# Node prologue: a sixth early edge group, a third staged chunk of node rows in the scan tables, and the row means moved to PSUM

A Trainium2 kernel in raw Bass, reviewed for correctness before it was run.

## The reference

~~~python
import numpy as np
import jax
import jax.numpy as jnp
def _softmax(x, axis=-1):
    return jax.nn.softmax(x, axis=axis)
def _gelu(x):
    return jax.nn.gelu(x, approximate=True)
def _silu(x):
    return jax.nn.silu(x)
def _sigmoid(x):
    return jax.nn.sigmoid(x)
def _layernorm(x, axis=-1, eps=1e-05):
    m = jnp.mean(x, axis=axis, keepdims=True)
    v = jnp.var(x, axis=axis, keepdims=True)
    return (x - m) / jnp.sqrt(v + eps)
def _scatter_add(tgt, idx, src, axis=0):
    return tgt.at[idx].add(src)
def _segment_sum(src, seg, n):
    return jax.ops.segment_sum(src, seg, n)
kernel_name = 'mk_gnn_preln_d1_gnn_r8_35f293'
def setup_inputs(seed: int=0):
    np.random.seed(seed)
    _w = jnp.asarray
    def _rec_inputs():
        import jax
        import jax.numpy as jnp
        _gk = jax.random.key(seed)
        x = -0.000202 + 1 * jax.random.normal(jax.random.fold_in(_gk, 1), (12500, 128), jnp.float32)
        _s = jax.random.randint(jax.random.fold_in(_gk, 2), (100000,), 0, 12500, jnp.int32)
        _d = jax.random.randint(jax.random.fold_in(_gk, 3), (100000,), 0, 12500, jnp.int32)
        _loop = jnp.arange(12500, dtype=jnp.int32)
        src = jnp.concatenate([_s, _d, _loop])
        dst = jnp.concatenate([_d, _s, _loop])
        _o = jnp.argsort(dst, stable=True)
        src = src[_o]
        dst = dst[_o]
        edge_attr_64 = 0.000155561 + 1.00019 * jax.random.normal(jax.random.fold_in(_gk, 11), (212500, 64), jnp.float32)
        return (x, src, dst, edge_attr_64)
    x, src, dst, edge_attr_64 = _rec_inputs()
    def _L0_gnn_setup():
        import jax, jax.numpy as jnp
        import numpy as np
        N_NODES, N_EDGES = (6250, 75000)
        NODE_DIM, EDGE_DIM = (128, 64)
        H, HD = (4, 32)
        key = jax.random.key(seed)
        k = jax.random.split(key, 6)
        node_features = jax.random.normal(k[0], (N_NODES, NODE_DIM), jnp.float32)
        edge_indices = jax.random.randint(k[1], (2, N_EDGES), 0, N_NODES, jnp.int32)
        edge_features = jax.random.normal(k[2], (N_EDGES, EDGE_DIM), jnp.float32)
        W_node = jax.random.normal(k[3], (H * HD, NODE_DIM), jnp.float32) / np.sqrt(NODE_DIM).astype(np.float32)
        W_edge = jax.random.normal(k[4], (H * HD, EDGE_DIM), jnp.float32) / np.sqrt(EDGE_DIM).astype(np.float32)
        a = jax.random.normal(k[5], (H, 3 * HD), jnp.float32)
        return {'node_features': node_features, 'edge_indices': edge_indices, 'edge_features': edge_features, 'W_node': W_node, 'W_edge': W_edge, 'a': a}
    _L0_gnn_all = _L0_gnn_setup()
    _L0_gnn_in = {k: v for k, v in _L0_gnn_all.items() if k in ('W_node', 'W_edge', 'a')}
    del _L0_gnn_all
    return {'x': x, 'src': src, 'dst': dst, 'edge_attr_64': edge_attr_64, 'L0_gnn_W_node': _L0_gnn_in['W_node'], 'L0_gnn_W_edge': _L0_gnn_in['W_edge'], 'L0_gnn_a': _L0_gnn_in['a']}
def reference(x, src, dst, edge_attr_64, L0_gnn_W_node, L0_gnn_W_edge, L0_gnn_a):
    import jax
    import jax.numpy as jnp
    def _L0_gnn_ref(node_features, edge_indices, edge_features, W_node, W_edge, a):
        import jax, jax.numpy as jnp
        import numpy as np
        N_NODES, N_EDGES = (6250, 75000)
        NODE_DIM, EDGE_DIM = (128, 64)
        H, HD = (4, 32)
        num_nodes = node_features.shape[0]
        num_edges = edge_indices.shape[1]
        h = (node_features @ W_node.T).reshape(num_nodes, H, HD)
        e = (edge_features @ W_edge.T).reshape(num_edges, H, HD)
        src, tgt = (edge_indices[0], edge_indices[1])
        h_src = h[src]
        h_tgt = h[tgt]
        att_in = jnp.concatenate([h_src, h_tgt, e], axis=-1)
        att = jnp.sum(att_in * a, axis=-1)
        att = jnp.where(att > 0, att, 0.2 * att)
        m = jnp.maximum(jax.ops.segment_max(att, tgt, num_segments=num_nodes), 0.0)
        ex = jnp.exp(att - m[tgt])
        ones = jnp.ones((num_edges,), node_features.dtype)
        deg = jax.ops.segment_sum(ones, tgt, num_segments=num_nodes)
        denom = jax.ops.segment_sum(ex, tgt, num_segments=num_nodes) + (num_edges - deg)[:, None] * jnp.exp(-m)
        w = ex / denom[tgt]
        h_prime = jax.ops.segment_sum(w[:, :, None] * h_src, tgt, num_segments=num_nodes)
        return h_prime.reshape(num_nodes, H * HD)
    edge_index = jnp.stack([src, dst])
    h = jnp.maximum(_layernorm(x, axis=-1), 0.0)
    x = x + _L0_gnn_ref(h, edge_index, edge_attr_64, L0_gnn_W_node, L0_gnn_W_edge, L0_gnn_a)
    return x
_drawn_inputs = setup_inputs
def setup_inputs(seed=0):
    import zlib
    import numpy as np
    out = dict(_drawn_inputs(seed))
    spreads = {}
    factors = {}
    for name, (base, spread) in spreads.items():
        noise = np.random.default_rng([zlib.crc32(name.encode()), seed]).standard_normal(out[name].shape)
        drawn = base * np.exp(spread * noise) if base else spread * noise
        out[name] = jnp.asarray(drawn.astype(out[name].dtype))
    for name, factor in factors.items():
        out[name] = (out[name] * factor).astype(out[name].dtype)
    return out
~~~

## The kernel before

This version passed the check below.

Parts that the change does not touch are left out, as marked.

~~~python
from contextlib import ExitStack
import concourse.bass as bass
from concourse import mybir
from concourse.alu_op_type import AluOpType as ALU
F32 = mybir.dt.float32
F32R = mybir.dt.float32r
BF16 = mybir.dt.bfloat16
I32 = mybir.dt.int32
U8 = mybir.dt.uint8
ACT = mybir.ActivationFunctionType
AX_X = mybir.AxisListType.X
P = 128
N_NODES, N_EDGES, DIM, EDIM = 12500, 212500, 128, 64
HEADS, HD = 4, 32
TILES = 8
GROUP = TILES * P
GPS = 4
SUPER = GPS * GROUP
SUPERS = -(-N_EDGES // SUPER)
GROUPS = SUPERS * GPS
RING = 4
SLOTS = RING * GPS
WINDOWS = -(-N_NODES // P)
SPARE = WINDOWS
STEPS = GROUPS + WINDOWS
PAIRS = STEPS // 2 + 1
ROW = DIM + HEADS
HV = HD + 1
DEG = HEADS * HV
MX = DEG + 1
VALS = MX + HEADS
ZROW = 2 * TILES * HEADS + 2 * TILES
PAIR = GPS // 2
LEAD = 3 * GPS
ZMAX, ZEND, ZDST = TILES * HEADS, 2 * TILES * HEADS, 2 * TILES * HEADS + TILES
CHUNK = 7
CHUNKS = WINDOWS // CHUNK
EARLY = GPS + 1
ALL_CHUNKS = CHUNKS + EARLY
STAGED = 2
LAST_TILES = -(-(N_EDGES - (GROUPS - 1) * GROUP) // P)
LAST_LANDED = (GPS - 1) * TILES + LAST_TILES
NEG = -3.0e38
EPS = 1e-5
SLOPE = 0.2
SCOL = 3 * P
S2W = 6 * HEADS
GH = GPS * HEADS
TERMS = 4
ZAT = 32
TROWS = GPS * TERMS + 2
LOW, HIGH = 15, 112
assert CHUNKS * CHUNK == WINDOWS and SUPERS % RING == 0 and 2 * PAIRS + 3 <= SCOL
def load(nc, e, numbers, largest, checked=False):
    _, got = nc.values_load_multi_w_load_instructions(
        numbers, engines=[e.engine],
        skip_runtime_bounds_check_because="the tables are clamped to these bounds")
    if checked:
        return [nc.s_assert_within(v, 0, most) for v, most in zip(got, largest)]
    return [nc.s_assert_within(v, 0, most, skip_runtime_bounds_check_because="clamped tables")
            for v, most in zip(got, largest)]
def walk(nc, e, bounds, b, pair, beside=((None, None),) * 4, pairs=None):
    lo, hi = pairs or load(nc, e, bounds[0:1, bass.ds(b, 2)], [PAIRS - 2, PAIRS], True)
# ... lines 64 to 66 left out
    with e.If(third < hi):
        with e.Fori(third, hi) as u:
            pair(u)
    return hi
def build(nc, x, x_rows, src_l, dst_l, dst_groups, dst_first, dst_last, edges, w_node, w_edge, a, out):
    table = nc.dram_tensor("h_table", (WINDOWS * P, ROW), F32, kind="Internal").ap()
    terms = nc.dram_tensor("dst_terms", (GROUPS, TERMS, GROUP), BF16, kind="Internal").ap()
    place_terms = nc.dram_tensor("place_terms", (TERMS + 2, P), BF16, kind="Internal").ap()
    resets = nc.dram_tensor("resets", (GROUPS, HEADS, 2, GROUP), BF16, kind="Internal").ap()
    with ExitStack() as ctx:
        def sb(name, shape, dt=F32):
            return ctx.enter_context(nc.sbuf_tensor(name, shape, dt))
        def psum(name, cols=512):
            return ctx.enter_context(nc.psum_tensor(name, [P, cols], F32))
        def sem(name):
            return ctx.enter_context(nc.semaphore(name))
        own = {}
        def own_sems(e, prefix, names):
            made = [sem(prefix + n) for n in names.split()]
            own.setdefault(e, []).extend(made)
            return made
        x_all = sb("x_all", [P, WINDOWS + 2, DIM])
        live = sb("live", [P, VALS])
        gath = sb("gath", [P, SLOTS, TILES * ROW])
        zz = sb("zz", [P, SLOTS, ZROW])
        onehot_mem = sb("onehot", [P, 2, TILES, P])
# ... lines 93 to 110 left out
        idx = sb("idx", [P, RING, GPS * TILES], I32)
        s2 = sb("s2", [P, WINDOWS + 2, 3 * HEADS], BF16)
        s2_live = sb("s2_live", [P, 6 * HEADS], BF16)
        tables = sb("tables", [P, 6, SCOL])
        base, in_next, in_this, keep, go_this, go_next = (tables[:, k, :] for k in range(6))
        dst_next = tables[:, :, :].rearrange("p k c -> p (k c)")[
            :, 0:GROUPS * TILES].rearrange("p (g t) -> p g t", t=TILES).bitcast(I32)
        dst_here = onehot_mem[:, :, :, :].rearrange("p b t j -> p (b t j)")[
# ... lines 119 to 135 left out
        ab = sb("ab", [P, 2, HEADS])
        step_cols = sb("step_cols", [P, 4 * 4])
        unseen = sb("unseen", [P, HEADS])
        others = sb("others", [P, 1])
        den = sb("den", [P, HEADS])
        w_cat = sb("w_cat", [P, DIM + 2 * HEADS])
        w_edge_bd = sb("w_edge_bd", [P, 2 * HEADS])
        eps = sb("eps", [P, 1])
        one = sb("one", [P, 1])
        wide = ROW + HEADS
        gath_flat = gath[:, :, :].rearrange("p s c -> p (s c)")
        bits = bits_mem[:, :, :, :].rearrange("p i t j -> p (i t j)").bitcast(F32)
        most = (CHUNKS - STAGED) * CHUNK
        rows_main = gath_flat[:, EARLY * TILES * ROW:][:, 0:most * wide].rearrange(
            "p (w c) -> p w c", c=wide)
        rows_tail = onehot_mem[:, :, :, :].rearrange("p b t j -> p (b t j)")[
            :, 0:STAGED * CHUNK * wide].rearrange("p (w c) -> p w c", c=wide)
        flat = vals_mem[:, :, :, :].rearrange("p b t c -> p (b t c)")
        hn = [flat[:, i * GROUP:(i + 1) * GROUP].rearrange("p (w d) -> p w d", d=DIM)
              for i in range(2)]
        hn_t = [ef[:, i, :].rearrange("p (w d) -> p w d", d=DIM) for i in range(2)]
        early = zz[:, :, :].rearrange("p s c -> p (s c)")
        stats = early[:, 0:WINDOWS * 6].rearrange("p (w c) -> p w c", c=6)
        twice_mean, var, gap, rstd = (early[:, (6 + i) * WINDOWS:(7 + i) * WINDOWS] for i in range(4))
        s2_keep = tables[:, :, :].rearrange("p k c -> p (k c)")[
            :, GROUPS * TILES:GROUPS * TILES + WINDOWS * HEADS].rearrange("p (w h) -> p w h", h=HEADS)
        zero_row = bits[:, 2 * GROUPS:3 * GROUPS]
        wn_sb = sb("wn_sb", [P, DIM])
        reset_mem = ef[:, :, :].rearrange("p g c -> p (g c)")[0:GROUPS // 2, :].bitcast(BF16)
        first_all, last_all = (reset_mem[:, k * 2 * GROUP:(k + 1) * 2 * GROUP].rearrange(
            "p (g e) -> p g e", e=GROUP) for k in range(2))
        dst_rows = rows_mem[0:GROUPS // 2, 0:2 * GROUP].bitcast(I32).rearrange(
            "p (g e) -> p g e", e=GROUP)
        dst_low = onehot_mem[0:GROUPS // 2, :, :, :].rearrange("p b t j -> p (b t j)").bitcast(
            I32).rearrange("p (g e) -> p g e", e=GROUP)
        terms_out = [gath[0:GROUPS // 2, (RING - 1) * GPS + k, 0:GROUP].bitcast(BF16).rearrange(
            "p (g e) -> p g e", e=GROUP) for k in range(TERMS)]
        place_high, place_low = (flag_mem[32:33, 1, (1 + k) * 2 * P:(2 + k) * 2 * P].bitcast(I32)
                                 for k in range(2))
# ... lines 175 to 183 left out
        o_row, g_row, w_row, sel_row, at_row = (
            flag_mem[at:at + 1, :, :].rearrange("p k c -> p (k c)").bitcast(I32)[
                :, k * SCOL:(k + 1) * SCOL]
            for at, k in ((32, 1), (64, 0), (64, 1), (96, 0), (96, 1)))
        bank_tz = psum("bank_tz", 2 * 512)
        bank_t, bank_z = bank_tz[:, 0:512], bank_tz[:, 512:1024]
        bank_w = [psum(f"bank_w{i}") for i in range(2)]
        bank_rn = psum("bank_rn", 2 * 512)
        bank_r, bank_n = bank_rn[:, 0:512], bank_rn[:, 512:1024]
        bank_p = psum("bank_p")
        bank_s = psum("bank_s")
        s2e = [bank_s[:, i * TILES * S2W:(i + 1) * TILES * S2W] for i in range(2)]
        half_p = [bank[:, 0:VALS] for bank in (bank_p, bank_w[1])]
        ex_p = [bank[:, 2 * P:2 * P + TILES * HEADS] for bank in (bank_p, bank_w[1])]
        ring_p = bank_w[0][:, 0:P].bitcast(BF16)
        normed = bank_w[0][:, P:2 * P]
        scaled_p = [bank[:, 2 * P + TILES * HEADS:][:, 0:DEG] for bank in (bank_p, bank_w[1])]
        z_edge = bank_r[:, 0:GPS * TILES * HEADS].rearrange(
            "p (g t h) -> p g t h", t=TILES, h=HEADS)
        z_back = bank_n[:, 0:TILES * GH]
        d_w, d_dst, d_last, d_store, d_ef, d_out, d_fill = (
            sem(n) for n in ("d_w", "d_dst", "d_last", "d_store", "d_ef", "d_out", "d_fill"))
        d_rows, d_flags, d_reset = sem("d_rows"), sem("d_flags"), sem("d_reset")
        d_terms_out, d_terms, d_place_out, d_place = (
            sem(n) for n in ("d_terms_out", "d_terms", "d_place_out", "d_place"))
        d_x = [sem(f"d_x{i}") for i in range(CHUNKS)]
        d_idx = [sem(f"d_idx{i}") for i in range(RING)]
        d_early = sem("d_early")
        d_gath = [sem(f"d_gath{i}") for i in range(RING)]
        n_pe = sem("n_pe")
        passed = sem("passed")
        gathered, = own_sems("SP", "", "gathered")
        n_const, = own_sems("Pool", "", "n_const")
        (n_flags, n_bits, n_place, n_set, n_stat, n_cen, n_wt, n_var, n_rstd, n_s2, z_cols_done, scan_f,
         scan_b, released) = own_sems(
            "DVE", "", "n_flags n_bits n_place n_set n_stat n_cen n_wt n_var n_rstd n_s2 z_cols_done scan_f "
            "scan_b released")
        n_sqrt, n_relu, n_arow, n_turned, n_last, n_terms, z_ready = own_sems(
            "ACT", "", "n_sqrt n_relu n_arow n_turned n_last n_terms z_ready")
        n_t, n_mm, r_full, e_mm, z_back_done = own_sems(
            "PE", "", "n_t n_mm r_full e_mm z_back_done")
        (s_s2, s_xy, s_lk, s_dd, s_mc, s_oh, s_v, s_mn, s_da, s_db, s_dg, s_am, s_tp,
         s_ac, s_dn, s_rc, s_no, s_ou) = own_sems(
# ... lines 227 to 230 left out
        N_CONST = 5
# ... lines 232 to 243 left out
        def row_bank(c, k):
            return ((bank_p, bank_r)[c % 2], bank_s, bank_n)[k]
        def width(c):
            return CHUNK if c < CHUNKS else TILES
        def rows_before(c):
            return c * CHUNK if c < CHUNKS else WINDOWS + (c - CHUNKS) * TILES
        def places(c):
            at = c * CHUNK if c < CHUNKS else (c - CHUNKS) * TILES
            return slice(at, at + width(c))
        def pair_places(k):
            return slice(places(2 * k).start, places(min(2 * k + 1, ALL_CHUNKS - 1)).stop)
        def ends_pair(c):
            return c % 2 == 1 or c == ALL_CHUNKS - 1
        def node_rows(c):
            if c < CHUNKS:
                return x_all[:, c * CHUNK:(c + 1) * CHUNK, :]
            return gath[:, c - CHUNKS, :].rearrange("p (t c) -> p t c", c=ROW)[:, :, 0:DIM]
        def made_rows(c, k):
            if c < CHUNKS - STAGED:
                return rows_main[:, c * CHUNK + k, :]
            if c < CHUNKS:
                return rows_tail[:, c * CHUNK + k - most, :]
            return gath[:, c - CHUNKS, k * ROW:(k + 1) * ROW]
        @block.sync
        def _(e):
            def load_resets(b):
                e.dma_start(flag_rows[:, :, :], resets[bass.ds(b * GPS, GPS), :, :, :].rearrange(
                    "g h k e -> (g h) k e")).then_inc(d_reset, 16)
            def load_terms(b, q):
                e.dma_start(terms_sb[0:GPS * TERMS, q * GROUP:(q + 1) * GROUP],
                            terms[bass.ds(b * GPS, GPS), :, :].rearrange("g k e -> (g k) e")
                            ).then_inc(d_terms, 16)
            e.dma_start(idx[:, 0, :], src_l[:, 0, :]).then_inc(d_idx[0], 16)
            for c in range(CHUNKS):
                e.dma_start(x_all[:, c * CHUNK:(c + 1) * CHUNK, :], x[:, c * CHUNK:(c + 1) * CHUNK, :]
                            ).then_inc(d_x[c], 16)
                if c == 0:
                    start(e, "SP")
            for q in range(1, RING):
                e.dma_start(idx[:, q, :], src_l[:, q, :]).then_inc(d_idx[q], 16)
            def store_rows(c, rows):
                wait(e, n_arow, c * CHUNK + CHUNK)
                e.dma_start(table[bass.ds(c * (CHUNK * P), CHUNK * P), :].rearrange(
                    "(w p) d -> p w d", p=P), rows).then_inc(d_store, 16)
            with e.Fori(0, CHUNKS - STAGED) as c:
                store_rows(c, rows_main[:, bass.ds(c * CHUNK, CHUNK), 0:ROW])
            for c in range(STAGED - 1):
                store_rows(CHUNKS - STAGED + c, rows_tail[:, c * CHUNK:(c + 1) * CHUNK, 0:ROW])
            at = (CHUNKS - 1) * CHUNK
            for first, stop in ((0, 3), (3, 5), (5, CHUNK)):
                wait(e, n_arow, at + stop)
                e.dma_start(table[(at + first) * P:(at + stop) * P, :].rearrange(
                    "(w p) d -> p w d", p=P), rows_tail[:, at + first - most:at + stop - most, 0:ROW]
                    ).then_inc(d_store, 16)
            e.wait_ge(d_store, 16 * (CHUNKS + 2))
            wait(e, n_s2, 2)
            e.dma_start(dst_rows, dst_groups).then_inc(d_rows, 16)
            e.dma_start(dst_next, dst_l[:, 1, :, :]).then_inc(d_dst, 16)
            e.dma_start(dst_here, dst_l[:, 0, :, :]).then_inc(d_dst, 16)
            wait(e, n_place, 2)
            e.dma_start(place_terms.rearrange("(o k) c -> o k c", o=1), place_row
                        ).then_inc(d_place_out, 16)
            for c in range(CHUNKS):
                e.dma_start(out[:, c * CHUNK:(c + 1) * CHUNK, :], x_all[:, c * CHUNK:(c + 1) * CHUNK, :]
                            ).then_inc(d_fill, 16)
            e.wait_ge(d_place_out, 16)
            for g in range(GPS):
                e.dma_start(place_sb[g * TERMS:(g + 1) * TERMS, g * P:(g + 1) * P],
                            place_terms[0:TERMS, :]).then_inc(d_place, 16)
            e.dma_start(place_sb[GPS * TERMS:TROWS, :].rearrange("k (g c) -> k g c", c=P),
                        place_terms[TERMS:TERMS + 2, :].rearrange("k (g c) -> k g c", g=1)
# ... lines 315 to 332 left out
            def landed(b, i, q, last_turn):
                n = LAST_LANDED if last_turn and q == RING - 1 else GPS * TILES
                less = (EARLY - GPS) * TILES if q == 1 else 0
                e.wait_ge(d_gath[q], i * (GPS * TILES * 16) + (n - less) * 16)
                e.sem_inc(gathered, 1)
# ... lines 338 to 388 left out
            u_end = nc.s_assert_within(
                walk(nc, e, bounds, SUPERS - 1, pair, (None,) * 4), 0, PAIRS - 1,
                skip_runtime_bounds_check_because="clamped tables")
            pair(u_end)
            e.wait_ge(d_out, e.snap(u_end * 32 + 64, min_val=64, max_val=32 * PAIRS + 64))
            settle(e)
        @block.gpsimd
        def _(e):
            start(e, "Pool")
            e.memset(x_all[:, WINDOWS:, :], 0.0).then_inc(n_const, 1)
            e.iota(ring[:, :], [[0, 2], [1, P]], base=0, channel_multiplier=0,
                   allow_small_or_imprecise_dtypes=True).then_inc(n_const, 1)
# ... lines 401 to 407 left out
            e.affine_select(out=ident[:, :], in_=ident[:, :], compare_op=ALU.not_equal, fill=1.0,
                            base=0, pattern=[[-1, P]], channel_multiplier=1).then_inc(n_pe, 1)
            e.wait_ge(d_idx[0], 16)
            for g in range(GPS):
                for t in range(TILES):
                    e.indirect_dma_start(
                        gath[:, g, t * ROW:t * ROW + DIM], None, x_rows,
                        bass.IndirectOffsetOnAxis(idx[:, 0, g * TILES + t:g * TILES + t + 1], 0)
                    ).then_inc(d_gath[0], 16)
            e.wait_ge(d_idx[1], 16)
            for g in range(EARLY - GPS):
                for t in range(TILES):
                    e.indirect_dma_start(
                        gath[:, GPS + g, t * ROW:t * ROW + DIM], None, x_rows,
                        bass.IndirectOffsetOnAxis(idx[:, 1, g * TILES + t:g * TILES + t + 1], 0)
                    ).then_inc(d_early, 16)
            e.wait_ge(d_store, 16 * (CHUNKS + 2))
            wait(e, n_s2, 2)
            def gathers(i, q, last_turn, first=0):
                wait(e, released, i * RING + q)
                e.wait_ge(d_idx[q], i * 16 + 16)
                settle(e)
                for g in range(first, GPS):
                    ahead = (i * RING + q) * GPS + g
                    if g and not (isinstance(i, int) and i == 0):
                        wait(e, s_b, ahead - LEAD)
                        settle(e)
                    last = last_turn and q == RING - 1 and g == GPS - 1
                    for t in range(LAST_TILES if last else TILES):
                        if t == TILES // 2 and not (isinstance(i, int) and i == 0):
                            wait(e, s_a, ahead - LEAD + 2)
                            settle(e)
                        e.indirect_dma_start(
                            gath[:, q * GPS + g, t * ROW:(t + 1) * ROW], None, table,
                            bass.IndirectOffsetOnAxis(
                                idx[:, q, g * TILES + t:g * TILES + t + 1], 0)
                        ).then_inc(d_gath[q], 16)
            for q in range(1, RING):
                if q == RING - 1:
                    e.wait_ge(d_terms_out, 16 * TERMS)
                gathers(0, q, False, EARLY - GPS if q == 1 else 0)
            with e.Fori(1, SUPERS // RING - 1) as i:
                for q in range(RING):
# ... lines 451 to 454 left out
        def _(e):
            start(e, "DVE")
            done = [0]
            def chain(ins):
                done[0] += 1
                ins.then_inc(n_set, 1)
                wait(e, n_set, done[0])
            e.sem_inc(released, 2)
            chain(e.memset(eps[:, :], 4.0 * EPS))
            chain(e.memset(one[:, :], 1.0))
            def statistics(c):
                ws = places(c)
                if c < CHUNKS:
                    e.wait_ge(d_x[c], 16)
                elif c == CHUNKS:
                    e.wait_ge(d_gath[0], GPS * TILES * 16)
                elif c == CHUNKS + GPS:
                    e.wait_ge(d_early, (EARLY - GPS) * TILES * 16)
                for k in range(width(c)):
                    e.bn_stats(stats[:, ws.start + k, :], node_rows(c)[:, k, :]).then_inc(n_stat, 1)
                e.wait_ge(n_stat, rows_before(c) + width(c) + 1)
                chain(e.tensor_tensor(twice_mean[:, ws], stats[:, ws, 1], stats[:, ws, 4], ALU.add))
            def centre(c):
                if c > 1:
                    e.wait_ge(n_t, 2 * c - 1)
                e.scalar_tensor_tensor(
                    out=hn[c % 2][:, 0:width(c), :], in0=node_rows(c), scalar=2.0,
                    in1=twice_mean[:, places(c)].rearrange("p (w o) -> p w o", o=1).to_broadcast(
                        [P, width(c), DIM]), op0=ALU.mult, op1=ALU.subtract).then_inc(n_cen, 1)
            def variances(k):
                ws = pair_places(k)
                st = stats[:, ws, :]
                e.tensor_tensor(var[:, ws], st[:, :, 2], st[:, :, 5], ALU.add).then_inc(n_var, 1)
                chain(e.tensor_tensor(gap[:, ws], st[:, :, 1], st[:, :, 4], ALU.subtract))
                chain(e.scalar_tensor_tensor(out=gap[:, ws], in0=gap[:, ws], scalar=DIM / 4.0,
                                             in1=gap[:, ws], op0=ALU.mult, op1=ALU.mult))
                e.wait_ge(n_var, 2 * k + 2)
                e.tensor_tensor(var[:, ws], var[:, ws], gap[:, ws], ALU.add).then_inc(n_var, 1)
            def inverse_roots(k):
                ws = pair_places(k)
                e.wait_ge(n_sqrt, k + 3)
                e.reciprocal(rstd[:, ws], rstd[:, ws]).then_inc(n_rstd, 1)
            def weights_in():
                e.wait_ge(d_w, 16 * 3)
                chain(e.memset(a_blk[:, :], 0.0))
                for h in range(HEADS):
                    r = slice(h * HD, (h + 1) * HD)
                    e.tensor_copy(a_blk[r, h::HEADS], a_cols[r, :]).then_inc(n_wt, 1)
            def weights_out():
                e.wait_ge(n_pe, 5)
                chain(e.memset(w_edge_bd[:, :], 0.0))
                e.tensor_copy(w_cat[:, :], bank_p[:, 0:DIM + 2 * HEADS]).then_inc(n_wt, 1)
                for i in range(2):
                    r = slice(i * EDIM, (i + 1) * EDIM)
                    e.tensor_copy(w_edge_bd[r, i * HEADS:(i + 1) * HEADS],
                                  bank_n[r, 0:HEADS]).then_inc(n_wt, 1)
                e.memset(s2[:, WINDOWS:, :], 0.0).then_inc(n_wt, 1)
            def keep_s2():
                wait(e, n_arow, WINDOWS)
                e.tensor_copy(s2_keep[:, 0:most, :], rows_main[:, :, ROW:wide]).then_inc(n_s2, 1)
                e.tensor_copy(s2_keep[:, most:, :], rows_tail[:, :, ROW:wide]).then_inc(n_s2, 1)
            def place_row_terms():
                e.memset(place_sb, 0.0).then_inc(n_place, 1)
                chain(e.memset(place_row[:, 0:2, :], 1.0))
                wait(e, n_const, 2)
                chain(e.tensor_copy(place_high, ring[32:33, 0:P]))
                chain(e.tensor_single_scalar(place_low, place_high, LOW, op=ALU.bitwise_and))
                chain(e.tensor_single_scalar(place_high, place_high, HIGH, op=ALU.bitwise_and))
                for k, part in enumerate((place_high, place_low)):
                    times, square = place_row[:, 2 + k, :], place_row[:, TERMS + k, :]
                    chain(e.tensor_scalar(times, part, -2.0, None, ALU.mult))
                    ins = e.scalar_tensor_tensor(out=square, in0=times, scalar=0.25, in1=times,
                                                 op0=ALU.mult, op1=ALU.mult)
                    if k == 0:
                        chain(ins)
                ins.then_inc(n_place, 1)
# ... lines 531 to 534 left out
                if c > 2 and c % 2 == 0 and c != CHUNKS:
                    inverse_roots(c // 2 - 1)
                if ends_pair(c):
                    variances(c // 2)
                if c == 1:
                    weights_out()
                centre(c)
                if c == 0:
                    weights_in()
                if c == 1:
                    inverse_roots(0)
                if c == CHUNKS:
                    place_row_terms()
                    keep_s2()
            inverse_roots((ALL_CHUNKS - 1) // 2)
            wait(e, n_s2, 2)
            s2_part = [s2[:, 0:WINDOWS, i * HEADS:(i + 1) * HEADS] for i in range(3)]
            for i in range(3):
                chain(e.tensor_copy(s2_part[i], s2_keep))
                if i < 2:
                    chain(e.tensor_tensor(s2_keep, s2_keep, s2_part[i], ALU.subtract))
            wait(e, n_mm, 3 * ALL_CHUNKS)
            wait(e, n_turned, 3)
            inner = first_all[:, :, 1:GROUP]
            for bank, g, at, n in turned_rows:
                e.tensor_tensor(inner[:, g, at:at + n], bank[0:GROUPS // 2, 0:n],
                                dst_rows[:, g, at + 1:at + 1 + n], ALU.not_equal
                                ).then_inc(n_flags, 1)
            wait(e, n_flags, 3)
            e.tensor_scalar(inner, inner, NEG, None, ALU.mult).then_inc(n_flags, 1)
            e.memset(first_all[:, :, 0:1], NEG).then_inc(n_flags, 1)
# ... lines 566 to 585 left out
            chain(e.tensor_tensor(weight[:, 0:GROUPS - 1], first_f[:, 1:GROUPS],
                                  first_f[:, 0:GROUPS - 1], ALU.subtract))
            chain(e.memset(weight[:, GROUPS - 1:GROUPS], 2.0 * WINDOWS * P))
            chain(e.scalar_tensor_tensor(out=weight, in0=span_f, scalar=-float(P), in1=weight,
                                         op0=ALU.mult, op1=ALU.add))
            for i in range(3):
                at = slice(i, i + 1)
                chain(e.tensor_scalar(cmp_s, ends, step_id[:, at], None, ALU.is_le))
                chain(e.tensor_reduce(cnt[:, at], cmp_s, AX_X, ALU.add))
                chain(e.tensor_tensor(cmp_s, cmp_s, weight, ALU.mult))
                chain(e.tensor_reduce(b_col[:, at], cmp_s, AX_X, ALU.add))
            chain(e.scalar_tensor_tensor(out=b_col, in0=step_id, scalar=float(P), in1=b_col,
                                         op0=ALU.mult, op1=ALU.add))
# ... lines 599 to 624 left out
            def every(row, s):
                return row[:, s + 2:s + 2 * PAIRS + 1:2]
            for k, (row, s) in enumerate(((g_row, 2), (o_row, 2), (w_row, -2), (w_row, -1),
                                          (g_row, 3), (o_row, 3))):
# ... lines 629 to 636 left out
            for k in range(2):
                chain(e.tensor_copy(act_rec[:, :, k], every(w_row, k + 1)))
                chain(e.tensor_copy(sp_rec[:, :, k], every(w_row, k - 2)))
            for k, (row, at) in enumerate(((o_row, 2), (w_row, 2), (g_row, 3), (o_row, 3))):
                chain(e.tensor_copy(first_rec[:, k:k + 1], row[:, at:at + 1]))
            chain(e.tensor_copy(bounds[:, 1:SUPERS + 1], ends[0:1, GPS - 1::GPS]))
            chain(e.tensor_scalar(bounds[:, SUPERS:SUPERS + 1], bounds[:, SUPERS:SUPERS + 1], 1.0,
# ... lines 644 to 658 left out
            def z_columns(b, slot0):
                wait(e, gathered, b + 1)
                wait(e, e_mm, b * PAIR + PAIR)
                s1 = gath[:, bass.ds(slot0, GPS), :].rearrange("p g (t c) -> p g t c", c=ROW)[
                    :, :, :, DIM:ROW]
                zc = z_cols[:, :, :].rearrange("p t (g h) -> p g t h", h=HEADS)
                e.tensor_tensor(zc, z_edge, s1, ALU.add).then_inc(z_cols_done, 1)
# ... lines 666 to 686 left out
            def per_head(v):
                return v[:, 0:DEG].rearrange("p (h c) -> p h c", c=HV)
            def factor(k):
                return ab[:, k, :].rearrange("p (h o) -> p h o", o=1).to_broadcast([P, HEADS, HV])
            def last_live(q, s):
                wait(e, s_am, s)
# ... lines 693 to 720 left out
            def pair(u, beside=((None, None),) * 2):
# ... lines 722 to 727 left out
                for q in range(2):
# ... lines 729 to 771 left out
                    e.tensor_tensor(
                        vh[:, :, :, 0:HD],
                        gath[:, bass.ds(slot, 1), :].rearrange(
                            "p a (t c) -> p (a t) c", c=ROW)[:, :, 0:DIM].rearrange(
                            "p t (h c) -> p t h c", c=HD),
                        ex_p[q].rearrange("p (t h o) -> p t h o", h=HEADS, o=1)
# ... lines 778 to 792 left out
            def steps(beside):
# ... lines 794 to 799 left out
                e.reg_mov(end_pair, next_end)
                return hi
            def normalise(s, s_1):
                wait(e, s_ac, s_1)
# ... lines 804 to 825 left out
            def drain(u):
                u = nc.s_assert_within(u, 0, PAIRS - 1, skip_runtime_bounds_check_because="clamped tables")
                s0 = e.snap(u * 2, min_val=0, max_val=2 * PAIRS - 2)
                s1 = e.snap(s0 + 1, min_val=1, max_val=2 * PAIRS - 1)
# ... lines 830 to 849 left out
            def beside(b, slot0):
                def step_2():
                    load_end(b)
                    wait(e, z_ready, b * 4 + 2)
                return ((None, None), (None, None), (None, step_2),
                        (lambda: z_columns(b, slot0), lambda: scans(b)))
            e.wait_ge(d_fill, 16 * CHUNKS)
# ... lines 857 to 865 left out
        def _(e):
# ... lines 867 to 875 left out
            def roots(k):
# ... lines 877 to 879 left out
                if k == 0:
                    e.wait_ge(n_sqrt, 2)
                e.activation(rstd[:, ws], var[:, ws], ACT.Sqrt, bias=eps[:, :], scale=4.0 / DIM
                             ).then_inc(n_sqrt, 1)
            def relu_turned(c):
# ... lines 885 to 892 left out
            def rows_out(c):
                at, wanted = places(c).start, wide if c < CHUNKS else ROW
                e.wait_ge(n_rstd, c // 2 + 2)
                for k in range(width(c)):
                    if k % 3 == 0:
                        e.wait_ge(n_mm, c * 3 + k // 3 + 2)
                    j = k % 3 * wide
                    e.activation(made_rows(c, k), row_bank(c, k // 3)[:, j:j + wanted], ACT.Copy,
                                 scale=rstd[:, at + k:at + k + 1]).then_inc(n_arow, 1)
            wait(e, n_set, 1)
            e.activation(rstd[:, 0:1], eps[:, :], ACT.Sqrt, bias=eps[:, :], scale=4.0 / DIM
                         ).then_inc(n_sqrt, 1)
            for c in range(ALL_CHUNKS):
# ... lines 906 to 914 left out
            e.wait_ge(d_rows, 16)
            for bank, g, at, n in turned_rows:
                e.copy(bank[0:GROUPS // 2, 0:n], dst_rows[:, g, at:at + n]).then_inc(n_turned, 1)
            wait(e, n_relu, 2 * ALL_CHUNKS)
            e.wait_ge(d_dst, 32)
# ... lines 920 to 992 left out
            def drain(u):
                u = nc.s_assert_within(u, 0, PAIRS - 1, skip_runtime_bounds_check_because="clamped tables")
                s0 = e.snap(u * 2, min_val=0, max_val=2 * PAIRS - 2)
                s1 = e.snap(s0 + 1, min_val=1, max_val=2 * PAIRS - 1)
# ... lines 997 to 1014 left out
            def beside(b, slot0):
                def step_3():
                    z_copies(b, slot0)
                    z_maxima(b, slot0)
                return ((None, None), (lambda: z_places(b, slot0), None), (None, None),
                        (step_3, None))
            wait(e, n_const, N_CONST + 1)
# ... lines 1022 to 1036 left out
        def _(e):
            start(e, "PE")
            def weights():
# ... lines 1040 to 1042 left out
                e.matmul(bank_p[:, DIM:DIM + 2 * HEADS], wn_sb[:, :], a_blk[:, 0:2 * HEADS],
                         start=True, stop=True).then_inc(n_pe, 1)
                e.matmul(bank_n[:, 0:HEADS], we_sb[:, :], a_blk[:, 2 * HEADS:3 * HEADS], start=True,
                         stop=True).then_inc(n_pe, 1)
            def turn_nodes(c):
# ... lines 1048 to 1055 left out
            def project(c):
                wanted = wide if c < CHUNKS else ROW
                for k in range(width(c)):
                    if k in (0, 4):
# ... lines 1060 to 1062 left out
                    if k in (3, 6) and c:
                        wait(e, n_arow, rows_before(c - 1) + (6 if k == 3 else width(c - 1)))
                    j = k % 3 * wide
                    ins = e.matmul(row_bank(c, k // 3)[:, j:j + wanted], hn_t[c % 2][:, k, :],
                                   w_cat[:, 0:wanted], start=True, stop=True)
# ... lines 1068 to 1104 left out
            def maxima(b):
# ... lines 1106 to 1111 left out
                ins.then_inc(z_back_done, 1)
            def distances(sel, at):
                for k in range(2):
                    ins = e.matmul(bank_tz[:, k * 512:(k + 1) * 512], place_sb[:, bass.ds(sel, P)],
                                   terms_sb[:, bass.ds(at + k * 512, 512)], start=True, stop=True)
                ins.then_inc(s_t, 1)
            def spread_s2(buf, count):
# ... lines 1119 to 1147 left out
            def beside(b):
                return ((lambda: e.wait_ge(d_terms, b * 16 + 16), None, None),
                        (None, None, lambda: both_products(b)),
                        (None, None, None),
# ... lines 1152 to 1171 left out
def kernel(x, src, dst, edge_attr_64, L0_gnn_W_node, L0_gnn_W_edge, L0_gnn_a):
# ... lines 1173 to 1178 left out
    src_l = np.ascontiguousarray(
        src_pad.reshape(SUPERS, GPS * TILES, P).transpose(2, 0, 1))
    dst_pad = np.full(total, WINDOWS * P - 1, np.int32)
    dst_pad[:N_EDGES] = dst
    follows = np.full((GROUPS, GROUP), -1, np.int32)
# ... lines 1184 to 1188 left out
    edges = np.ascontiguousarray(edges.reshape(SUPERS, PAIR, 2, GROUP, EDIM).transpose(
        0, 1, 2, 4, 3).reshape(SUPERS, PAIR, P, GROUP).transpose(0, 2, 1, 3))
    x_pad = np.zeros((WINDOWS * P, DIM), np.float32)
    x_pad[:N_NODES] = x
    x_rows = x_pad
# ... lines 1194 to 1203 left out
    aps = [nc.dram_tensor(f"in_{n}", v.shape, mybir.dt.from_np(v.dtype), kind="ExternalInput").ap()
           for n, v in arrays.items()]
    out = nc.dram_tensor("out_x", (P, WINDOWS + 2, DIM), F32, kind="ExternalOutput").ap()
# ... lines 1207 to 1210 left out
~~~

## The change

The change lets one more edge group be gathered straight from the input and normalised and projected on the spot, so six of the sixteen gather slots are filled before the node table exists. The room this takes from the node rows held in `gath` is regained by staging one chunk in `tables`, ahead of the two already staged in `onehot_mem`. Each early group past the first super gets its own DMA semaphore. The doubled row means move from SBUF to the unused tail of a PSUM bank, so that centring a chunk reads only one operand from SBUF.

~~~diff
--- before.py
+++ after.py
@@ -34,11 +34,11 @@
 LEAD = 3 * GPS
 ZMAX, ZEND, ZDST = TILES * HEADS, 2 * TILES * HEADS, 2 * TILES * HEADS + TILES
 CHUNK = 7
 CHUNKS = WINDOWS // CHUNK
-EARLY = GPS + 1
+EARLY = GPS + 2
 ALL_CHUNKS = CHUNKS + EARLY
-STAGED = 2
+STAGED = 3
 LAST_TILES = -(-(N_EDGES - (GROUPS - 1) * GROUP) // P)
 LAST_LANDED = (GPS - 1) * TILES + LAST_TILES
 NEG = -3.0e38
 EPS = 1e-5
@@ -147,17 +147,20 @@
         bits = bits_mem[:, :, :, :].rearrange("p i t j -> p (i t j)").bitcast(F32)
         most = (CHUNKS - STAGED) * CHUNK
         rows_main = gath_flat[:, EARLY * TILES * ROW:][:, 0:most * wide].rearrange(
             "p (w c) -> p w c", c=wide)
+        rows_mid = tables[:, :, :].rearrange("p k c -> p (k c)")[
+            :, 0:CHUNK * wide].rearrange("p (w c) -> p w c", c=wide)
+        tail = most + CHUNK
         rows_tail = onehot_mem[:, :, :, :].rearrange("p b t j -> p (b t j)")[
-            :, 0:STAGED * CHUNK * wide].rearrange("p (w c) -> p w c", c=wide)
+            :, 0:(WINDOWS - tail) * wide].rearrange("p (w c) -> p w c", c=wide)
         flat = vals_mem[:, :, :, :].rearrange("p b t c -> p (b t c)")
         hn = [flat[:, i * GROUP:(i + 1) * GROUP].rearrange("p (w d) -> p w d", d=DIM)
               for i in range(2)]
         hn_t = [ef[:, i, :].rearrange("p (w d) -> p w d", d=DIM) for i in range(2)]
         early = zz[:, :, :].rearrange("p s c -> p (s c)")
         stats = early[:, 0:WINDOWS * 6].rearrange("p (w c) -> p w c", c=6)
-        twice_mean, var, gap, rstd = (early[:, (6 + i) * WINDOWS:(7 + i) * WINDOWS] for i in range(4))
+        var, gap, rstd = (early[:, (6 + i) * WINDOWS:(7 + i) * WINDOWS] for i in range(3))
         s2_keep = tables[:, :, :].rearrange("p k c -> p (k c)")[
             :, GROUPS * TILES:GROUPS * TILES + WINDOWS * HEADS].rearrange("p (w h) -> p w h", h=HEADS)
         zero_row = bits[:, 2 * GROUPS:3 * GROUPS]
         wn_sb = sb("wn_sb", [P, DIM])
@@ -200,16 +203,17 @@
         scaled_p = [bank[:, 2 * P + TILES * HEADS:][:, 0:DEG] for bank in (bank_p, bank_w[1])]
         z_edge = bank_r[:, 0:GPS * TILES * HEADS].rearrange(
             "p (g t h) -> p g t h", t=TILES, h=HEADS)
         z_back = bank_n[:, 0:TILES * GH]
+        twice_mean = bank_n[:, 512 - WINDOWS:512]
         d_w, d_dst, d_last, d_store, d_ef, d_out, d_fill = (
             sem(n) for n in ("d_w", "d_dst", "d_last", "d_store", "d_ef", "d_out", "d_fill"))
         d_rows, d_flags, d_reset = sem("d_rows"), sem("d_flags"), sem("d_reset")
         d_terms_out, d_terms, d_place_out, d_place = (
             sem(n) for n in ("d_terms_out", "d_terms", "d_place_out", "d_place"))
         d_x = [sem(f"d_x{i}") for i in range(CHUNKS)]
         d_idx = [sem(f"d_idx{i}") for i in range(RING)]
-        d_early = sem("d_early")
+        d_early = [sem(f"d_early{i}") for i in range(EARLY - GPS)]
         d_gath = [sem(f"d_gath{i}") for i in range(RING)]
         n_pe = sem("n_pe")
         passed = sem("passed")
         gathered, = own_sems("SP", "", "gathered")
@@ -260,10 +264,12 @@
             return gath[:, c - CHUNKS, :].rearrange("p (t c) -> p t c", c=ROW)[:, :, 0:DIM]
         def made_rows(c, k):
             if c < CHUNKS - STAGED:
                 return rows_main[:, c * CHUNK + k, :]
+            if c == CHUNKS - STAGED:
+                return rows_mid[:, k, :]
             if c < CHUNKS:
-                return rows_tail[:, c * CHUNK + k - most, :]
+                return rows_tail[:, c * CHUNK + k - tail, :]
             return gath[:, c - CHUNKS, k * ROW:(k + 1) * ROW]
         @block.sync
         def _(e):
             def load_resets(b):
@@ -286,18 +292,19 @@
                 e.dma_start(table[bass.ds(c * (CHUNK * P), CHUNK * P), :].rearrange(
                     "(w p) d -> p w d", p=P), rows).then_inc(d_store, 16)
             with e.Fori(0, CHUNKS - STAGED) as c:
                 store_rows(c, rows_main[:, bass.ds(c * CHUNK, CHUNK), 0:ROW])
-            for c in range(STAGED - 1):
-                store_rows(CHUNKS - STAGED + c, rows_tail[:, c * CHUNK:(c + 1) * CHUNK, 0:ROW])
+            store_rows(CHUNKS - STAGED, rows_mid[:, :, 0:ROW])
+            for c in range(STAGED - 2):
+                store_rows(CHUNKS - STAGED + 1 + c, rows_tail[:, c * CHUNK:(c + 1) * CHUNK, 0:ROW])
             at = (CHUNKS - 1) * CHUNK
             for first, stop in ((0, 3), (3, 5), (5, CHUNK)):
                 wait(e, n_arow, at + stop)
                 e.dma_start(table[(at + first) * P:(at + stop) * P, :].rearrange(
-                    "(w p) d -> p w d", p=P), rows_tail[:, at + first - most:at + stop - most, 0:ROW]
+                    "(w p) d -> p w d", p=P), rows_tail[:, at + first - tail:at + stop - tail, 0:ROW]
                     ).then_inc(d_store, 16)
             e.wait_ge(d_store, 16 * (CHUNKS + 2))
-            wait(e, n_s2, 2)
+            wait(e, n_s2, 3)
             e.dma_start(dst_rows, dst_groups).then_inc(d_rows, 16)
             e.dma_start(dst_next, dst_l[:, 1, :, :]).then_inc(d_dst, 16)
             e.dma_start(dst_here, dst_l[:, 0, :, :]).then_inc(d_dst, 16)
             wait(e, n_place, 2)
@@ -419,11 +426,11 @@
                 for t in range(TILES):
                     e.indirect_dma_start(
                         gath[:, GPS + g, t * ROW:t * ROW + DIM], None, x_rows,
                         bass.IndirectOffsetOnAxis(idx[:, 1, g * TILES + t:g * TILES + t + 1], 0)
-                    ).then_inc(d_early, 16)
+                    ).then_inc(d_early[g], 16)
             e.wait_ge(d_store, 16 * (CHUNKS + 2))
-            wait(e, n_s2, 2)
+            wait(e, n_s2, 3)
             def gathers(i, q, last_turn, first=0):
                 wait(e, released, i * RING + q)
                 e.wait_ge(d_idx[q], i * 16 + 16)
                 settle(e)
@@ -467,10 +474,10 @@
                 if c < CHUNKS:
                     e.wait_ge(d_x[c], 16)
                 elif c == CHUNKS:
                     e.wait_ge(d_gath[0], GPS * TILES * 16)
-                elif c == CHUNKS + GPS:
-                    e.wait_ge(d_early, (EARLY - GPS) * TILES * 16)
+                elif c >= CHUNKS + GPS:
+                    e.wait_ge(d_early[c - CHUNKS - GPS], TILES * 16)
                 for k in range(width(c)):
                     e.bn_stats(stats[:, ws.start + k, :], node_rows(c)[:, k, :]).then_inc(n_stat, 1)
                 e.wait_ge(n_stat, rows_before(c) + width(c) + 1)
                 chain(e.tensor_tensor(twice_mean[:, ws], stats[:, ws, 1], stats[:, ws, 4], ALU.add))
@@ -511,9 +518,10 @@
                 e.memset(s2[:, WINDOWS:, :], 0.0).then_inc(n_wt, 1)
             def keep_s2():
                 wait(e, n_arow, WINDOWS)
                 e.tensor_copy(s2_keep[:, 0:most, :], rows_main[:, :, ROW:wide]).then_inc(n_s2, 1)
-                e.tensor_copy(s2_keep[:, most:, :], rows_tail[:, :, ROW:wide]).then_inc(n_s2, 1)
+                e.tensor_copy(s2_keep[:, most:tail, :], rows_mid[:, :, ROW:wide]).then_inc(n_s2, 1)
+                e.tensor_copy(s2_keep[:, tail:, :], rows_tail[:, :, ROW:wide]).then_inc(n_s2, 1)
             def place_row_terms():
                 e.memset(place_sb, 0.0).then_inc(n_place, 1)
                 chain(e.memset(place_row[:, 0:2, :], 1.0))
                 wait(e, n_const, 2)
@@ -546,9 +554,9 @@
                 if c == CHUNKS:
                     place_row_terms()
                     keep_s2()
             inverse_roots((ALL_CHUNKS - 1) // 2)
-            wait(e, n_s2, 2)
+            wait(e, n_s2, 3)
             s2_part = [s2[:, 0:WINDOWS, i * HEADS:(i + 1) * HEADS] for i in range(3)]
             for i in range(3):
                 chain(e.tensor_copy(s2_part[i], s2_keep))
                 if i < 2:
~~~

## The check

The check is the build for the chip, then a run in the instruction-level simulator with its race detector on. The run must end, and the outputs must be finite and agree with the reference within bounds. The ways it can end:

A. it passes
B. a data race: two accesses to the same memory (SBUF, PSUM or DRAM) that nothing orders, a PSUM bank conflict among them
C. a semaphore race: a wait that different increments can meet, or an increment or clear that is not ordered with a wait and can change what the wait sees
D. deadlock or hang: instructions wait on each other for ever, whether the build finds the cycle, the simulator stops, or the run times out
E. NaN or inf turns up in an output or on the way
F. wrong values: finite, but they differ from the reference by more than the check allows
G. a read of memory that was never written or still holds another tile's data, or an access out of bounds
H. the build refuses the kernel: no space, an operand or instruction that the hardware rules do not allow, or a check of the builder such as low-precision accumulation
I. the chip stops the program with an error

## The review, before the run

**Capacity and aliases.**
- `gath` holds 16·8·132 = 16896 floats per partition. `rows_main` now starts at 6·1056 = 6336 and takes 77·136 = 10472, so it ends at 16808 and fits.
- `rows_mid` takes floats 0..952 of the 2304 in `tables`. `s2_keep` takes 1664..2056, so the two are disjoint.
- `dst_next` covers 0..1664 and overlaps `rows_mid`. SP loads it only after `e.wait_ge(d_store, 16 * (CHUNKS + 2))` and `wait(e, n_s2, 3)`, so both readers of `rows_mid` have finished.
- `rows_tail` still holds 14·136 = 1904 of 2048 floats. Chunk 12 maps to rows 0..7, and chunk 13 starts at 91 − 84 = 7.

**Counts.**
- Stores are 11 in the loop, one for `rows_mid`, one for chunk 12 and three for chunk 13. That is 16, equal to CHUNKS + 2.
- `keep_s2` increments `n_s2` three times, and all three visible waits ask for 3.
- Each `d_early[g]` receives 8·16 = 128, equal to `TILES * 16`. Splitting the semaphore avoids a partial wait that mixed DMA increments could meet.
- For ring 1, `gathers(0, 1, ...)` starts at group 2. `landed` subtracts 16 tiles, so the first turn expects 16·16 = 256, which is what is issued.

**Twenty chunks instead of nineteen.**
- The last pair is now full (18, 19). `variances(9)` runs at c = 19 and `inverse_roots(9)` after the loop.
- Early places end at 48, within 98.
- The last chunk now projects into `bank_r` rather than `bank_p`. `z_edge` also lives in `bank_r`, so PE must not begin the edge products before ACT has read chunk 19. That wait is in omitted code; if it assumed the old parity, it would race.

**Operands.** The PSUM write is fp32. `centre` has one PSUM tensor input and one SBUF input. PE columns in `bank_n` end at 268 and the means begin at 414, so no bytes overlap. A `start=True` matmul clears written-bits, not data, so the means survive.

**Least trusted: `twice_mean = bank_n[:, 512 - WINDOWS:512]`.** Disjoint columns are not enough. The Trainium skill's PSUM page says that two different engines on the same bank and 32-partition quadrant collide even at different columns, and asks for ordering by bank and quadrant.

`bank_n` is busy throughout this phase:
- DVE writes it in `statistics(c)` and reads it for up to 8·128 elements in `centre(c)`.
- - PE writes it in `weights()`, at k = 6 of every `project(c)`, and at k = 7 where `width(c)` is 8.
- ACT reads it through `row_bank(c, 2)` in `rows_out(c)`.

All of these span all or most of the partitions.

Nothing visible orders DVE's accesses against the other two:
- The `weights()` matmul into `bank_n` is released by `n_wt` from `weights_in()` at c = 0. DVE then goes on to `statistics(1)`, which writes `twice_mean[:, 7:14]`, before it reaches `e.wait_ge(n_pe, 5)` in `weights_out()`. The two writes are unordered.
- `centre(c)` waits `n_t` for 2c − 1, which concerns the transposes that free `hn`. It does not wait for the bank-2 matmuls (`n_mm`) or for ACT's reads (`n_arow`) of the chunks just before it.
- PE's wait at k = 6 is on `n_arow`, ACT's reads of the previous chunk. It never waits for DVE to leave the bank.

Over 20 chunks this leaves dozens of unordered pairs: PE write against DVE read or write, and ACT read against DVE read or write. The earlier version kept the means in `zz`, and its visible row-bank handoffs give each bank to one engine at a time. A detector that tracks PSUM by bank will report this early. It passes only if PSUM is compared byte by byte.

**Numerics.** The arithmetic is unchanged, and the means stay fp32.

Chances: A 0.29, B 0.56, C 0.03, D 0.03, E 0.01, F 0.03, G 0.03, H 0.02, I 0.00.

Forecast: B.

## The result

The version failed with a data race.

~~~text
PsumBankConflict: PSUM bank conflict (core 0): DVE WRITE(bank_rn) and the earlier PE WRITE(bank_rn) both use PSUM bank 5, partitions 0-31, and nothing orders them: the earlier instruction is PE instruction #10 and engine DVE is only synchronized with PE instructions through #0. Two engines may not access one 2048-byte PSUM bank within the same 32-partition quadrant at the same time, reads included and whether or not their bytes overlap (here partitions 0-127 on PE and 0-127 on DVE): the bank is one single-ported RAM per partition and the hardware does not arbitrate. On trn2 the NEFF runs to completion and NRT reports TRAINIUM_NC_ERROR_TYPE_PSUM_COLLISION (NRT_EXEC_COMPLETED_WITH_ERR, code 1004), a colliding read can return corrupted data and a colliding Activation or DVE write is mostly dropped; measured for every pairing of a PE write, an Activation read or write and a DVE read or write in one block, clean across quadrants and across banks. Order the two with a semaphore wait, or put them on different banks. (neuron-cc's scheduler fences such pairs, in a pass concourse does not run; Tile serializes the accesses to each PSUM bank.)
Prior Instruction I-7877 :  PE Matmult out=[dt.float32@bank_rn_set+512:[[1024, 128], [1, 4]]] in=[dt.float32@a_blk_set+8:[[12, 128], [1, 4]], dt.float32@we_sb_set:[[128, 128], [1, 128]]] start_tensor_calc=True stop_tensor_calc=True tile_size=(128, 128) tile_position=(0, 0)  update:S[n_pe]++1
Current Instruction I-3931 : DVE TensorTensor wait:S[n_stat]>=15 out=[dt.float32@bank_rn_set+933:[[1024, 128], [1, 7]]] in=[dt.float32@zz_set+43:[[1280, 128], [6, 7]], dt.float32@zz_set+46:[[1280, 128], [6, 7]]] op=AluOpType.add  update:S[n_set]++1
~~~

## The repair

A later version passed the same check. Against the failing version:

~~~diff
--- before.py
+++ after.py
@@ -239,20 +239,20 @@
                 e.sem_inc(semaphore, 1)
         def wait(e, semaphore, count):
             e.wait_ge(semaphore, count + 1)
         def settle(e):
             e.sem_inc(passed, 1)
         turned_rows = ((bank_rn, 0, 0, GROUP - 1), (bank_p, 1, 0, 512), (bank_s, 1, 512, 511))
         turned_next = [(bank, slice(64 * k, min(64 * k + 64, GROUPS)))
                        for k, bank in enumerate((bank_w[0], bank_w[1], bank_t, bank_z))]
         turn_banks = [[bank_w[0], bank_w[1]], [bank_t, bank_z]]
-        def row_bank(c, k):
-            return ((bank_p, bank_r)[c % 2], bank_s, bank_n)[k]
+        def row_bank(k):
+            return (bank_p, bank_s, bank_r)[k]
         def width(c):
             return CHUNK if c < CHUNKS else TILES
         def rows_before(c):
             return c * CHUNK if c < CHUNKS else WINDOWS + (c - CHUNKS) * TILES
         def places(c):
             at = c * CHUNK if c < CHUNKS else (c - CHUNKS) * TILES
             return slice(at, at + width(c))
         def pair_places(k):
             return slice(places(2 * k).start, places(min(2 * k + 1, ALL_CHUNKS - 1)).stop)
@@ -508,19 +508,19 @@
                     r = slice(h * HD, (h + 1) * HD)
                     e.tensor_copy(a_blk[r, h::HEADS], a_cols[r, :]).then_inc(n_wt, 1)
             def weights_out():
                 e.wait_ge(n_pe, 5)
                 chain(e.memset(w_edge_bd[:, :], 0.0))
                 e.tensor_copy(w_cat[:, :], bank_p[:, 0:DIM + 2 * HEADS]).then_inc(n_wt, 1)
                 for i in range(2):
                     r = slice(i * EDIM, (i + 1) * EDIM)
                     e.tensor_copy(w_edge_bd[r, i * HEADS:(i + 1) * HEADS],
-                                  bank_n[r, 0:HEADS]).then_inc(n_wt, 1)
+                                  bank_r[r, 0:HEADS]).then_inc(n_wt, 1)
                 e.memset(s2[:, WINDOWS:, :], 0.0).then_inc(n_wt, 1)
             def keep_s2():
                 wait(e, n_arow, WINDOWS)
                 e.tensor_copy(s2_keep[:, 0:most, :], rows_main[:, :, ROW:wide]).then_inc(n_s2, 1)
                 e.tensor_copy(s2_keep[:, most:tail, :], rows_mid[:, :, ROW:wide]).then_inc(n_s2, 1)
                 e.tensor_copy(s2_keep[:, tail:, :], rows_tail[:, :, ROW:wide]).then_inc(n_s2, 1)
             def place_row_terms():
                 e.memset(place_sb, 0.0).then_inc(n_place, 1)
                 chain(e.memset(place_row[:, 0:2, :], 1.0))
@@ -899,19 +899,19 @@
                                  turn_banks[c % 2][k][:, 0:n * P].rearrange(
                                      "p (w c) -> p w c", c=P), ACT.Relu).then_inc(n_relu, 1)
             def rows_out(c):
                 at, wanted = places(c).start, wide if c < CHUNKS else ROW
                 e.wait_ge(n_rstd, c // 2 + 2)
                 for k in range(width(c)):
                     if k % 3 == 0:
                         e.wait_ge(n_mm, c * 3 + k // 3 + 2)
                     j = k % 3 * wide
-                    e.activation(made_rows(c, k), row_bank(c, k // 3)[:, j:j + wanted], ACT.Copy,
+                    e.activation(made_rows(c, k), row_bank(k // 3)[:, j:j + wanted], ACT.Copy,
                                  scale=rstd[:, at + k:at + k + 1]).then_inc(n_arow, 1)
             wait(e, n_set, 1)
             e.activation(rstd[:, 0:1], eps[:, :], ACT.Sqrt, bias=eps[:, :], scale=4.0 / DIM
                          ).then_inc(n_sqrt, 1)
             for c in range(ALL_CHUNKS):
                 if ends_pair(c):
                     roots(c // 2)
                 relu_turned(c)
                 if c and c != CHUNKS:
@@ -1044,40 +1044,38 @@
         @block.tensor
         def _(e):
             start(e, "PE")
             def weights():
                 e.wait_ge(d_w, 16 * 3)
                 wait(e, n_wt, HEADS)
                 e.transpose(bank_p[:, 0:DIM], wn_sb[:, :], ident[:, :]).then_inc(n_pe, 1)
                 e.matmul(bank_p[:, DIM:DIM + 2 * HEADS], wn_sb[:, :], a_blk[:, 0:2 * HEADS],
                          start=True, stop=True).then_inc(n_pe, 1)
-                e.matmul(bank_n[:, 0:HEADS], we_sb[:, :], a_blk[:, 2 * HEADS:3 * HEADS], start=True,
+                e.matmul(bank_r[:, 0:HEADS], we_sb[:, :], a_blk[:, 2 * HEADS:3 * HEADS], start=True,
                          stop=True).then_inc(n_pe, 1)
             def turn_nodes(c):
                 if c > 1:
                     e.wait_ge(n_relu, (c - 2) * 2 + 3)
                 e.wait_ge(n_cen, c + 2)
                 for k in range(width(c)):
                     ins = e.transpose(turn_banks[c % 2][k // 4][:, k % 4 * P:k % 4 * P + P],
                                       hn[c % 2][:, k, :], ident[:, :])
                     if k in (3, width(c) - 1):
                         ins.then_inc(n_t, 1)
             def project(c):
                 wanted = wide if c < CHUNKS else ROW
                 for k in range(width(c)):
                     if k in (0, 4):
                         e.wait_ge(n_relu, c * 2 + 1 + k // 4 + 1)
-                    if k == 0 and c > 1:
-                        wait(e, n_arow, rows_before(c - 2) + 3)
-                    if k in (3, 6) and c:
-                        wait(e, n_arow, rows_before(c - 1) + (6 if k == 3 else width(c - 1)))
+                    if k in (0, 3, 6) and c:
+                        wait(e, n_arow, rows_before(c - 1) + min(k + 3, width(c - 1)))
                     j = k % 3 * wide
-                    ins = e.matmul(row_bank(c, k // 3)[:, j:j + wanted], hn_t[c % 2][:, k, :],
+                    ins = e.matmul(row_bank(k // 3)[:, j:j + wanted], hn_t[c % 2][:, k, :],
                                    w_cat[:, 0:wanted], start=True, stop=True)
                     if k in (2, 5, width(c) - 1):
                         ins.then_inc(n_mm, 1)
             e.wait_ge(n_pe, 2)
             turn_nodes(0)
             weights()
             wait(e, n_wt, HEADS + 4)
             for c in range(ALL_CHUNKS):
                 if c and c + 1 < ALL_CHUNKS and c + 1 != CHUNKS:
~~~

## Which parts matter

Each of these was run through the same check:

- only the part of the repair at lines 517 to 517 (from `bank_n[r, 0:HEADS]).then_inc(n_wt, 1)`) of the failing version: read memory that it had not written, or went out of bounds ("RuntimeError: Attempt to read data for psum tensor bank_rn (id: 4) accessed memory that's uninitialized")
- only the part of the repair at lines 1053 to 1053 (from `e.matmul(bank_n[:, 0:HEADS], we_sb[:, :], a_blk[:, 2 * HEADS:3 * HEADS`) of the failing version: read memory that it had not written, or went out of bounds ("RuntimeError: Attempt to read data for psum tensor bank_rn (id: 4) accessed memory that's uninitialized")
- the repair without its part at lines 517 to 517 (from `bank_n[r, 0:HEADS]).then_inc(n_wt, 1)`) of the failing version: read memory that it had not written, or went out of bounds ("RuntimeError: Attempt to read data for psum tensor bank_rn (id: 4) accessed memory that's uninitialized")
- the repair without its part at lines 1053 to 1053 (from `e.matmul(bank_n[:, 0:HEADS], we_sb[:, :], a_blk[:, 2 * HEADS:3 * HEADS`) of the failing version: read memory that it had not written, or went out of bounds ("RuntimeError: Attempt to read data for psum tensor bank_rn (id: 4) accessed memory that's uninitialized")

## Why

**The fault.** The change places the row means in PSUM with `twice_mean = bank_n[:, 512 - WINDOWS:512]`. `bank_n` is columns 512 to 1023 of `bank_rn`, so the means begin at column 512 + 414 = 926. PE and ACT already use that bank during the prologue. The change moves no user out and adds no wait that orders these users against the means.

**The reported pair.** The DVE instruction writes seven columns at `bank_rn_set+933`, which is 926 + 7, so it is `twice_mean[:, 7:14]`. Its wait `S[n_stat]>=15` is `rows_before(1) + width(1) + 1` = 7 + 7 + 1. It is therefore the closing `tensor_tensor` of `statistics(1)`. The PE instruction writes four columns at `bank_rn_set+512` from `we_sb` and `a_blk`, which is the third instruction of `weights()`.

Two program orders explain the message:
- On DVE, `weights_in()` at c = 0 raises `n_wt`. DVE then reaches `statistics(1)`. Its first visible wait on PE, `e.wait_ge(n_pe, 5)`, comes only in `weights_out()` at c = 1, after that write. This fits "only synchronized with PE instructions through #0".
- On PE, `wait(e, n_wt, HEADS)` releases `weights()` once `weights_in()` is done. PE does not wait for `statistics(1)`.

The two writes share no bytes but share bank 5 on all partitions. Chunk 0's means are safe: `statistics(0)` and `centre(0)` precede `weights_in()`, and PE waits for `n_cen` and `n_wt`.

**The repair.** Four edits work together, and `twice_mean` stays where it was.
- The `weights()` matmul goes to `bank_r[:, 0:HEADS]`, which takes PE instruction #10 out of bank 5.
- `weights_out()` reads `bank_r[r, 0:HEADS]`, following that matmul.
- `row_bank(k)` returns `(bank_p, bank_s, bank_r)[k]`. The projections at k = 6 and 7 and ACT's reads of them leave `bank_n`.
- `project` waits for chunk c − 1 at k = 0, where it waited for the chunk before that one; its waits at k = 3 and 6 keep their values. The new wait is needed because `bank_p` and `bank_r` no longer alternate, so each bank is reused on every chunk.

This cures the fault. In the visible prologue only DVE then touches `bank_n`, until ACT fills `bank_rn` for `turned_rows`. That later write is ordered: `centre` raises `n_cen`, PE turns and projects the chunk, and ACT reads the projection before it copies. Where ACT's last `rows_out` call stands is not printed, but the later version passed.

**What the part runs decide.** Each of the two weight edits, alone or as the only one left out, ends in a read of uninitialised `bank_rn`. Writer and reader then name different halves, so these two lines must move together. The runs do not show which edit removes the race. In two of them the weights matmul still writes `bank_n`, yet the uninitialised read is what is reported.

**Not settled.** The two weight edits as a pair, without the `row_bank` and `project` edits, were not run. By the code they would not be enough: PE's bank-2 matmul of `project(0)` would still write `bank_n`, while `centre(1)`, which has no `n_t` wait because `c > 1` is false, reads the means there. This rests on `if c and` in PE's loop, by which the turn of chunk 1, which would order the two, does not come before `project(0)`; the rest of that loop is not printed. Putting the means back in `zz`, where the version before the change held them, would also take them out of the bank; the old layout used 980 of its 1280 floats per partition. It was not run.

**Unconnected.** `rows_mid`, the `rows_tail` offsets, the three `n_s2` increments, `d_early` and `EARLY` are unchanged by the repair, and the later version passed with them.

## On a chip

It can do harm. The Trainium skill's PSUM page reports that a TensorE write overlapping in time with a VectorE write in one bank and quadrant raises `PSUM_COLLISION` (status 1004) and that the VectorE write is mostly dropped; for disjoint columns this write pair was measured on one host. A dropped write would leave wrong means for chunk 1's rows, but whether the two writes actually meet in time on a chip was not run.

## The review in hindsight

The review was right, and it named the exact pair that the tool reports: the `weights()` matmul into `bank_n` against `statistics(1)` writing `twice_mean[:, 7:14]` before `e.wait_ge(n_pe, 5)`. The deciding step was "Disjoint columns are not enough", followed by placing the release of PE in `weights_in()` and DVE's first wait on PE in code order.

Two statements go further than the code. "Nothing visible orders DVE's accesses against the other two" and "It never waits for DVE to leave the bank" are too broad: `n_cen` orders the `statistics(c)` and `centre(c)` of a chunk ahead of its transposes and so ahead of its `project(c)`. What lacks an order is `weights()` and PE's or ACT's work on a chunk against some of DVE's later chunks. "Dozens of unordered pairs" was not counted; one pair worked through would have been enough.

The 0.29 left for a pass rested on a byte-wise comparison of PSUM, although the bank and quadrant rule it cited covers disjoint columns.

## What to carry to other kernels

When a buffer moves into unused columns of a PSUM bank, list every engine that touches that bank while the buffer lives, and require an order for each pair on different engines that shares a 32-partition quadrant; disjoint columns do not separate them. Semaphores that were laid out for the bank's old users need not cover the new one. The cure here gave the newcomer a bank that only its own engine uses for that time. With such a move, check that the producer and the reader of whatever is moved away change together, that the waits of banks which lose their alternation are worked out again, and that the bank's next user is ordered after the newcomer.
